# A change to a kernel

A Trainium2 kernel in raw Bass. Each change is traced through the code before it is run; then its result is given, and at the end why.

## The inputs

From the reference program:

~~~python
kernel_name = 'mk_conv_preact_d4_conv_nchw64_r2_9d4c15'
~~~

The reference program's inputs, by name, type and shape:

~~~text
x: float32 [2, 32, 64, 64]
L0_conv_conv_w: float32 [32, 32, 3, 3]
L0_conv_off_w: float32 [18, 32, 3, 3]
L0_conv_off_b: float32 [18]
L0_conv_mask_w: float32 [9, 32, 3, 3]
L0_conv_mask_b: float32 [9]
L0_conv_gamma: float32 [32]
L0_conv_beta: float32 [32]
L1_conv_weight: float32 [32, 32, 1, 1]
L1_conv_alpha_x: float32 []
L1_conv_alpha_w: float32 []
L2_conv_offset_w: float32 [18, 32, 3, 3]
L2_conv_offset_b: float32 [18]
L2_conv_deform_w: float32 [32, 32, 3, 3]
L2_conv_deform_b: float32 [32]
L3_conv_w1: float32 [32, 32]
L3_conv_b1: float32 [32]
L3_conv_w2: float32 [32, 32]
L3_conv_b2: float32 [32]
L3_conv_w3: float32 [32, 32]
L3_conv_b3: float32 [32]
~~~

## The kernel

This version passes the check below. Parts that the changes do not touch are left out, as marked.

~~~python
import concourse.bass as bass
from concourse import mybir
from contextlib import ExitStack
F32 = mybir.dt.float32
BF16 = mybir.dt.bfloat16
I32 = mybir.dt.int32
U32 = mybir.dt.uint32
ALU = mybir.AluOpType
ACT = mybir.ActivationFunctionType
AXIS_X = mybir.AxisListType.X
B, C, H, W = 2, 32, 64, 64
N = H * W
TAPS = 9
P = 128
TILES = N // P
GRID = H + 1
QPIX = -(-GRID * GRID // P) * P
QTILES = QPIX // P
BLK = 512
NBLK = N // BLK
CORNERS = 4
OFFS = 3 * TAPS
BN_EPS = 1e-5
GN_EPS = 1e-5
POOL_CONSTS = 10 + 12
DEFORMS = 2
SPLITS = 3
PAIRS = TILES // 2
KEY_PAIRS = TILES // 2
FIRST_MERGED = 6
MERGED = (PAIRS - FIRST_MERGED) // 2
CHUNKS = [3] * 4 + [2] * 10 + [0] * 2
SCORES, SUMS, FREE, SAMPLES = 0, 4, 5, 7
def build(nc, x, off_w, off_b, conv_w, gamma, beta, l1_w, l1_ax, l1_aw, off2_w, off2_b, conv2_w, conv2_b,
          w12, b12, w3, b3, out):
    ctx = ExitStack()
    with ctx:
        def sb(name, shape, dt=F32):
            return ctx.enter_context(nc.sbuf_tensor(name, shape, dt))
        def sem(name):
            return ctx.enter_context(nc.semaphore(name))
        quad_table = [[nc.dram_tensor(f"quad_table_{d}_{b}", [QPIX, CORNERS * C], F32, kind="Internal").ap()
                       for b in range(B)] for d in range(DEFORMS)]
        xs = sb("x_state", [C, B, N])
# ... lines 45 to 47 left out
        qa, ka, qb, kb = (att[:, s, :] for s in range(4))
# ... lines 49 to 52 left out
        g2 = sb("normed", [2 * C, N])
        scratch = sb("scratch", [P, 4096])
# ... lines 55 to 75 left out
        w3_sb = sb("w3_sb", [C + 1, 2 * C])
        stats = sb("stats", [C, B * NBLK, 6])
        eps = sb("eps", [C, 1])
        mv = sb("mv", [C, 16, 4])
        norm = sb("norm", [C, 16, 2])
        maxes = sb("maxes", [P, 4, NBLK])
        neg_max = sb("neg_max", [P, 3, 4])
        nm_parts = sb("nm_parts", [P, 4, SPLITS], BF16)
        psum = ctx.enter_context(nc.psum_tensor("psum", [P, 8, BLK], F32))
        def part(n, width, dt=F32):
            a = scratch[:, n:n + width]
            return a if dt == F32 else a.bitcast(dt)
        CO = TILES * TAPS * 2
        offs = part(0, TILES * OFFS)
        pos = part(864, CO)
        floor_i = part(864 + CO, CO, I32)
        floor_f = part(864 + 2 * CO, CO)
        above = part(864 + 3 * CO, CO)
        frac = part(864 + 3 * CO, 2 * CO).rearrange("p (t k c w) -> p t k c w", t=TILES, k=TAPS, c=2)
        att_sum = scratch[0:2 * C, 0:4 * BLK].rearrange("p (s n) -> p s n", s=4)
        f3 = [quads[:, b, 0:TILES * 2 * C].rearrange("p (t c) -> p t c", t=TILES) for b in range(B)]
        consts_loaded = sem("consts_loaded"); x_loaded = [sem(f"x_loaded_{b}") for b in range(B)]
        out_stored = sem("out_stored")
        pool_consts = sem("pool_consts"); ident_made = sem("ident_made"); bias_spread = sem("bias_spread")
        dve = sem("dve_chain")
        var_ready = sem("var_ready"); dev_ready = sem("dev_ready"); norm_ready = sem("norm_ready")
        quads_ready = sem("quads_ready"); convs = sem("convs_done"); offs_ready = sem("offs_ready")
        rows_turned = sem("rows_turned"); rows_copied = sem("rows_copied")
# ... lines 104 to 111 left out
        g3_ready = sem("g3_ready"); f_mm = sem("f_mm"); f_hi = sem("f_hi"); f_rem = sem("f_rem")
        f_parts = sem("f_parts"); spread = [sem(f"parts_spread_{b}") for b in range(B)]
        f3_mm = sem("f3_mm"); f3_ready = sem("f3_ready")
        chunk_scored = sem("chunk_scored"); maxed = sem("maxed"); nm_steps = sem("nm_steps")
        nm_ready = sem("nm_ready"); nm_mm = sem("nm_mm"); nm_rows = sem("nm_rows")
        scored = sem("scores_ready"); probs_ready = sem("probs_ready"); summed = sem("sums_done")
        sum_steps = sem("sum_steps"); x_final = sem("x_final")
        block = ctx.enter_context(nc.Block())
        SHIFTS = [(sy, sx, [(dy, dx) for dy in range(2) for dx in range(2)
                            if (dy == 1 or sy == 0) and (dx == 1 or sx == 0)]) for sy in range(2) for sx in range(2)]
        N_CONST = 16 * (9 * DEFORMS + 14)
        CHUNK_N = TILES // NBLK * NBLK
        NM_STEPS, SUM_STEPS = 5, 5
        def lin(n, scale=1, off=0):
            var, step, start = n
            if isinstance(var, int):
                return (var * step + start) * scale + off
            return var * (step * scale) + (start * scale + off)
        def wait(eng, semaphore, value):
            if not isinstance(value, int) or value > 0:
                eng.wait_ge(semaphore, value)
        def norm_at(stage, b):
            return [(0, 0), (0, 1), (0, B), (1, 0), (2, 0), (1, 1), (2, 1), (3, 0), (3, 1)].index((stage, b))
        def phase(d, b):
            return B * d + b
        def pair_of(i, step=1, start=0):
            return (i, step, start)
        def tile_no(d, b, pair, u):
            var, step, start = pair
            return (var, 2 * step, 2 * start + TILES * phase(d, b) + u)
        def merged_pair(j, t):
            var, step, start = j
            return (var, 2 * step, 2 * start + FIRST_MERGED + t // 2), t % 2
        def quad_write(op, q, d, b, on_scalar=False):
            dy, dx = q // 2, q % 2
            dst = quads[C * q:C * q + C, b, 0:GRID * GRID].rearrange("p (y x) -> p y x", x=GRID)
            dst = dst[:, 1 - dy:1 - dy + H, 1 - dx:1 - dx + W]
            src = xs[:, b, :].rearrange("p (y x) -> p y x", x=W)
            n = norm_at(2 * d, b)
            if on_scalar:
                return op(dst, src, ACT.Identity, scale=norm[:, n, 0:1], bias=norm[:, n, 1:2])
            return op(dst, src, norm[:, n, 0:1], norm[:, n, 1:2], ALU.mult, ALU.add)
        def signs(b):
            return y_all[C * 2:C * 3, b * N:(b + 1) * N]
        @block.sync
        def _(sp):
            for b in range(B):
                sp.dma_start(xs[:, b, :], x[b].rearrange("c h w -> c (h w)")).then_inc(x_loaded[b], 16)
            sp.wait_ge(pool_consts, 2)
            for d, w in enumerate((off_w, off2_w)):
# ... lines 162 to 185 left out
            for b in range(B):
                sp.wait_ge(f_parts, b + 1)
                if b:
                    sp.wait_ge(summed, KEY_PAIRS * NBLK * b)
                hi, mid, lo = (parts[:, s, :] for s in range(SPLITS))
                for dst, at, src in ((qa, 0, hi), (qa, 1, hi), (qa, 2, mid), (qa, 3, mid), (qb, 0, hi), (qb, 1, lo)):
                    sp.dma_start(dst[C * at:C * at + C, :], src[0:C, :]).then_inc(spread[b], 16)
                for dst, at, src in ((ka, 0, hi), (ka, 1, mid), (ka, 2, hi), (ka, 3, mid), (kb, 0, lo), (kb, 1, hi)):
                    sp.dma_start(dst[C * at:C * at + C, :], src[C:2 * C, :]).then_inc(spread[b], 16)
                sp.wait_ge(x_final, NBLK * (b + 1))
                sp.dma_start(out[b].rearrange("c h w -> c (h w)"), xs[:, b, :]).then_inc(out_stored, 16)
            sp.wait_ge(out_stored, 16 * B)
        @block.gpsimd
        def _(pool):
            made = [0]
            def const(ins):
                made[0] += 1
                ins.then_inc(pool_consts, 1)
                pool.wait_ge(pool_consts, made[0])
# ... lines 205 to 227 left out
            for d in range(DEFORMS):
                pool.wait_ge(norm_ready, norm_at(2 * d, 0) + 1)
                quad_write(pool.tensor_scalar, 3, d, 0).then_inc(quads_ready, 1)
                def gather(b, u):
                    for k in range(TAPS):
                        pool.indirect_dma_start(
                            out=gathered[:, u, k * CORNERS * C:(k + 1) * CORNERS * C], out_offset=None,
                            in_=quad_table[d][b],
                            in_offset=bass.IndirectOffsetOnAxis(ap=index_u[:, u, k:k + 1], axis=0),
                        ).then_inc(gathers[u], 16)
                for b in range(B):
# ... lines 239 to 243 left out
                    with pool.Fori(1 if b == 0 else 0, PAIRS) as i:
                        for u in range(2):
                            pool.wait_ge(samples, lin(tile_no(d, b, pair_of(i), u), 1, -1))
                            pool.nop(nofuse=True)
                            gather(b, u)
        @block.vector
        def _(v):
            count = [0]
            def step(ins):
                count[0] += 1
                ins.then_inc(dve, 1)
                v.wait_ge(dve, count[0])
            def normalise(n, tensor, gammas=None):
                for j, piece in enumerate(tensor):
                    last = v.bn_stats(stats[:, j, :], piece)
                step(last)
                v.bn_aggr(mv[:, n, 0:2], stats[:, 0:len(tensor), :]).then_inc(var_ready, 1)
                v.wait_ge(dev_ready, n + 1)
                if gammas is None:
                    step(v.reciprocal(norm[:, n, 0:1], mv[:, n, 2:3]))
                    v.scalar_tensor_tensor(norm[:, n, 1:2], mv[:, n, 0:1], -1.0, norm[:, n, 0:1],
                                           ALU.mult, ALU.mult).then_inc(norm_ready, 1)
                else:
                    step(v.reciprocal(mv[:, n, 3:4], mv[:, n, 2:3]))
                    step(v.tensor_tensor(norm[:, n, 0:1], mv[:, n, 3:4], gammas[0], ALU.mult))
                    step(v.scalar_tensor_tensor(norm[:, n, 1:2], mv[:, n, 0:1], -1.0, norm[:, n, 0:1],
                                                ALU.mult, ALU.mult))
                    v.tensor_tensor(norm[:, n, 1:2], norm[:, n, 1:2], gammas[1], ALU.add).then_inc(norm_ready, 1)
                v.wait_ge(norm_ready, n + 1)
            def pieces(t, b):
                return [t[:, b, BLK * j:BLK * j + BLK] for j in range(NBLK)]
            def two_quads(d, b):
                normalise(norm_at(2 * d, b), pieces(xs, b))
                for q in range(2):
                    quad_write(v.tensor_scalar, q, d, b).then_inc(quads_ready, 1)
            def offsets_of(d):
                width = OFFS - TAPS * d
                return offs[:, 0:TILES * width].rearrange("p (t c) -> p t c", c=width), width
            def corners(d, b):
                o, width = offsets_of(d)
                for h in range(2):
                    v.wait_ge(convs, 2 * phase(d, b) + h + 1)
                    last = v.tensor_tensor(
                        o[:, 16 * h:16 * h + 16, :],
                        psum[:, FREE + h, :].rearrange("p (t c) -> p t c", c=C)[:, :, 0:width],
                        off_b_all[:, d, None, 0:width].to_broadcast([P, 16, width]), ALU.add)
                last.then_inc(offs_ready, 1)
                v.wait_ge(offs_ready, phase(d, b) + 1)
                p4 = pos.rearrange("p (t k) -> p t k", t=TILES)
# ... lines 293 to 299 left out
            def indices(d, b):
# ... lines 301 to 314 left out
                                    ALU.mult)
                ff = floor_f.rearrange("p (t k c) -> p t k c", t=TILES, c=2)
                step(v.scalar_tensor_tensor(index_f[:, mine, :], ff[:, :, :, 0], float(GRID), ff[:, :, :, 1],
                                            ALU.mult, ALU.add))
                if b == 0:
                    v.tensor_copy(index_u[:, :, :], index_f[:, 0:2, :]).then_inc(index_ready, 1)
            def tile(d, b, pair, u):
                n = tile_no(d, b, pair, u)
                var, stp, start = pair
                v.wait_ge(gathers[u], lin((var, stp, start + PAIRS * phase(d, b)), 16 * TAPS, 16 * TAPS))
                nxt = lin((var, 2 * stp, 2 * start + TILES * b + u + 2))
                own = lin((var, 2 * stp, 2 * start + TILES * b + u))
                if isinstance(nxt, int):
                    rows, cols = slice(nxt, nxt + 1), slice(own, own + 1)
                else:
                    rows, cols = bass.ds(nxt, 1), bass.ds(own, 1)
                v.tensor_copy(index_u[:, u, :], index_f[:, rows, :].rearrange("p a k -> p (a k)"))
                wait(v, samples, lin(n))
                v.tensor_tensor(
                    weighted[:, :].rearrange("p (q k c) -> p k q c", q=CORNERS, c=C),
                    gathered[:, u, :].rearrange("p (k q c) -> p k q c", k=TAPS, q=CORNERS),
                    corner_w[:, cols, :].rearrange("p a (k q) -> p (a k) q", q=CORNERS)
                    [:, :, :, None].to_broadcast([P, TAPS, CORNERS, C]), ALU.mult).then_inc(tile_steps, 1)
                v.wait_ge(tile_steps, lin(n, 2, 1))
                half = 2 * TAPS * C
                v.tensor_tensor(weighted[:, 0:half], weighted[:, 0:half], weighted[:, half:2 * half], ALU.add)\
                    .then_inc(tile_steps, 1)
                v.wait_ge(tile_steps, lin(n, 2, 2))
                wait(v, turned, lin(n, 1, -1))
                v.tensor_tensor(sampled[:, u, :], weighted[:, 0:half // 2], weighted[:, half // 2:half], ALU.add)\
                    .then_inc(samples, 1)
            def finish(pair, u):
                v.wait_ge(outs, lin(tile_no(1, 1, pair, u), 1, 1))
                var, stp, start = pair
                at = lin((var, 2 * stp, 2 * start + u), P)
                here = slice(at, at + P) if isinstance(at, int) else bass.ds(at, P)
                v.scalar_tensor_tensor(xs[:, 1, here], psum[0:C, SAMPLES, 3 * P:4 * P], col[:, 2:3], xs[:, 1, here],
                                       ALU.add, ALU.add).then_inc(outs_read, 1)
            def do_pair(d, b, pair):
                for u in range(2):
                    tile(d, b, pair, u)
                    if (d, b) == (1, 1):
                        finish(pair, u)
            def pairs(d, b, beside):
                for i in range(len(beside)):
                    do_pair(d, b, pair_of(i))
                    for work in beside[i]:
                        work()
                if (d, b) != (1, 1):
                    with v.Fori(len(beside), PAIRS) as i:
                        do_pair(d, b, pair_of(i))
            def l1_normed(b):
                n = norm_at(1, b)
                normalise(n, pieces(xs, b))
                v.tensor_scalar(g2[0:C, :], xs[:, b, :], norm[:, n, 0:1], norm[:, n, 1:2], ALU.mult, ALU.add)\
                    .then_inc(l1_g, 1)
            def l1_sign_ste(b):
                v.wait_ge(l1_tanh, b + 1)
                th, sg = scratch[2 * C:3 * C, :], signs(b)
                step(v.tensor_tensor(sg, sg, th, ALU.subtract))
                v.tensor_tensor(g2[C:2 * C, :], sg, th, ALU.add).then_inc(l1_signs, 1)
            def l1_add_out(b):
                for j in range(NBLK):
                    v.wait_ge(l1_mm, NBLK * b + j + 1)
                    here = slice(BLK * j, BLK * j + BLK)
                    v.tensor_tensor(xs[:, b, here], xs[:, b, here], psum[0:C, FREE + j % 2, :], ALU.add)\
                        .then_inc(l1_add, 1)
                v.wait_ge(l1_add, NBLK * (b + 1))
            def l3_normed(b):
                if b == 0:
                    v.wait_ge(outs_read, TILES * phase(1, 1))
                    step(v.tensor_tensor(xs[:, b, :], xs[:, b, :], ys[:, b, :], ALU.add))
                    v.memset(g2[C:C + 1, :], 1.0)
                n = norm_at(3, b)
                normalise(n, pieces(xs, b))
                v.tensor_scalar(g2[0:C, :], xs[:, b, :], norm[:, n, 0:1], norm[:, n, 1:2], ALU.mult, ALU.add)\
                    .then_inc(g3_ready, 1)
            hi, mid, lo = (parts[:, s, :] for s in range(SPLITS))
            rem = scratch[0:2 * C, :]
            def l3_remainder(b):
                for j in range(NBLK):
                    here = slice(BLK * j, BLK * j + BLK)
                    v.wait_ge(f_hi, NBLK * b + j + 1)
                    v.tensor_tensor(rem[:, here], psum[0:2 * C, SCORES + j % 4, :], hi[:, here], ALU.subtract)\
                        .then_inc(f_rem, 1)
                v.wait_ge(f_rem, NBLK * (b + 1))
            def l3_parts(b):
                step(v.tensor_copy(mid, rem))
                v.tensor_tensor(lo, rem, mid, ALU.subtract).then_inc(f_parts, 1)
                if b == 0:
                    v.memset(kb[2 * C:2 * C + SPLITS, :], 1.0)
                for h in range(4):
                    v.wait_ge(f3_mm, 4 * b + h + 1)
                    v.tensor_copy(f3[b][:, 8 * h:8 * h + 8, :],
                                  psum[:, FREE + h % 2, :].rearrange("p (t c) -> p t c", t=8)).then_inc(f3_ready, 1)
            def queries(b, j, off=0):
                var, stp, start = j
                return (var, stp, start + NBLK * b + off)
            def largest(b, j, chunks):
                for c in chunks:
                    v.wait_ge(chunk_scored, lin(queries(b, j), CHUNK_N, c + 1))
                    v.reduce_max(maxes[:, c // NBLK, c % NBLK:c % NBLK + 1], psum[:, FREE + c % 2, :], AXIS_X)\
                        .then_inc(maxed, 1)
            def negated(b, j):
# ... lines 419 to 426 left out
                for k, op in enumerate(ops):
                    op().then_inc(nm_steps, 1)
                    v.wait_ge(nm_steps, lin(q, NM_STEPS, k + 1))
                v.tensor_tensor(nm_parts[:, :, 2], neg_max[:, 2, :], nm_parts[:, :, 1], ALU.subtract)\
                    .then_inc(nm_ready, 1)
            def maxima_row(b, j):
                v.wait_ge(nm_mm, lin(queries(b, j), 1, 1))
                at = lin(j, BLK)
                here = slice(at, at + BLK) if isinstance(at, int) else bass.ds(at, BLK)
                v.tensor_copy(qb[2 * C:2 * C + SPLITS, here], psum[2 * C:2 * C + SPLITS, FREE, :]).then_inc(nm_rows, 1)
            def sums(b, j):
                q = queries(b, j)
                v.wait_ge(summed, lin(q, KEY_PAIRS, KEY_PAIRS))
                v.tensor_copy(att_sum[:, 0, :], psum[2 * C:4 * C, SUMS, :]).then_inc(sum_steps, 1)
                v.wait_ge(sum_steps, lin(q, SUM_STEPS, 1))
                v.tensor_tensor(att_sum[:, 1, :], psum[0:2 * C, SUMS, :], att_sum[:, 0, :], ALU.add)\
                    .then_inc(sum_steps, 1)
                v.wait_ge(sum_steps, lin(q, SUM_STEPS, 2))
                v.reciprocal(att_sum[0:C, 2, :], att_sum[C:2 * C, 1, :]).then_inc(sum_steps, 1)
            def onto_x(b, j):
                q = queries(b, j)
                at = lin(j, BLK)
                here = slice(at, at + BLK) if isinstance(at, int) else bass.ds(at, BLK)
                v.wait_ge(sum_steps, lin(q, SUM_STEPS, 3))
                v.tensor_tensor(att_sum[0:C, 3, :], att_sum[0:C, 1, :], att_sum[0:C, 2, :], ALU.mult)\
                    .then_inc(sum_steps, 1)
                v.wait_ge(sum_steps, lin(q, SUM_STEPS, 4))
                v.tensor_tensor(att_sum[0:C, 2, :], att_sum[0:C, 3, :], g2[0:C, here], ALU.add).then_inc(sum_steps, 1)
                v.wait_ge(sum_steps, lin(q, SUM_STEPS, 5))
                v.tensor_tensor(xs[:, b, here], xs[:, b, here], att_sum[0:C, 2, :], ALU.add).then_inc(x_final, 1)
            def attend(b, j, first=False, last=False, tiles=False):
                var, stp, start = j
                nxt, prev = (var, stp, start + 1), (var, stp, start - 1)
                c = 0
                for s in range(KEY_PAIRS):
                    if not last:
                        largest(b, nxt, range(c, c + CHUNKS[s]))
                        c += CHUNKS[s]
                    if s == 0 and not first:
                        sums(b, prev)
                    if s == 2 and not first:
                        onto_x(b, prev)
                    if tiles and s % 4 == 0:
                        tile(1, 1, *merged_pair(j, s // 4))
                    if tiles and s % 4 == 3:
                        finish(*merged_pair(j, s // 4))
                    if s == KEY_PAIRS - 2 and not last:
                        negated(b, nxt)
                    if s == KEY_PAIRS - 1 and not last:
                        maxima_row(b, nxt)
            def attention(b):
                joint = MERGED if b == 0 else 0
                attend(b, (0, 0, 0), first=True, tiles=joint > 0)
                if joint:
                    with v.Fori(1, joint) as j:
                        attend(b, (j, 1, 0), tiles=True)
                with v.Fori(max(joint, 1), NBLK - 1) as j:
                    attend(b, (j, 1, 0))
                attend(b, (0, 0, NBLK - 1), last=True)
                sums(b, (0, 0, NBLK - 1))
                onto_x(b, (0, 0, NBLK - 1))
                v.wait_ge(x_final, NBLK * (b + 1))
            v.wait_ge(bias_spread, 1)
            step(v.tensor_copy(off_b_all[:, :, :].rearrange("p d c -> p (d c)")[:, 0:OFFS + 2 * TAPS],
                               psum[:, SAMPLES, 0:OFFS + 2 * TAPS]))
            v.wait_ge(x_loaded[0], 16)
            v.wait_ge(pool_consts, POOL_CONSTS)
# ... lines 494 to 531 left out
        def _(act):
            act.wait_ge(pool_consts, 5)
            def deviation(n):
                act.wait_ge(var_ready, n + 1)
                act.activation(mv[:, n, 2:3], mv[:, n, 1:2], ACT.Sqrt, bias=eps[:, :]).then_inc(dev_ready, 1)
            def other_quads(d, b):
                n = norm_at(2 * d, b)
                deviation(n)
                act.wait_ge(norm_ready, n + 1)
                for q in (2, 3) if b else (2,):
                    quad_write(act.activation, q, d, b, on_scalar=True).then_inc(quads_ready, 1)
            def masks(b):
                act.wait_ge(offs_ready, b + 1)
                o = offs[:, 0:TILES * OFFS].rearrange("p (t c) -> p t c", c=OFFS)[:, :, 2 * TAPS:]
                act.activation(o, o, ACT.Sigmoid).then_inc(mask_ready, 1)
            def rows(d, b):
                ph = phase(d, b)
                if ph:
                    act.wait_ge(rows_stored[(ph - 1) // B][(ph - 1) % B], 48)
                for g in range(9):
                    act.wait_ge(rows_turned, 9 * ph + g + 1)
                    m = min(4, QTILES - 4 * g)
                    act.activation(quad_rows[:, 4 * g:4 * g + m, :].rearrange("p t e -> p (t e)"),
                                   psum[:, SCORES + (9 * ph + g) % 2, 0:m * P], ACT.Identity).then_inc(rows_copied, 1)
            def tile(d, b, pair, u):
                n = tile_no(d, b, pair, u)
                act.wait_ge(turned, lin(n, 1, 1))
                act.activation(vals[:, u, :], psum[0:3 * C, SAMPLES, 0:3 * P], ACT.Identity).then_inc(vals_ready, 1)
            def finish(d, b, pair, u):
                n = tile_no(d, b, pair, u)
                act.wait_ge(outs, lin(n, 1, 1))
                var, stp, start = pair
                at = lin((var, 2 * stp, 2 * start + u), P)
                here = slice(at, at + P) if isinstance(at, int) else bass.ds(at, P)
                bias = {} if d == 0 else {"bias": col[:, 2:3]}
                act.activation(ys[:, b, here], psum[0:C, SAMPLES, 3 * P:4 * P], ACT.Identity, **bias)\
                    .then_inc(outs_read, 1)
            def do_pair(d, b, pair):
                for u in range(2):
                    tile(d, b, pair, u)
                    if (d, b) != (1, 1):
                        finish(d, b, pair, u)
            def pairs(d, b, beside):
                for i in range(len(beside)):
                    do_pair(d, b, pair_of(i))
                    for work in beside[i]:
                        work()
                if (d, b) != (1, 1):
                    act.preload_act_table(ACT.Identity)
                    with act.Fori(len(beside), PAIRS) as i:
                        do_pair(d, b, pair_of(i))
            def l1_tanh_and_sign(b):
                act.wait_ge(l1_g, b + 1)
                if b:
                    act.wait_ge(l1_signs, b)
                act.activation(scratch[2 * C:3 * C, :], g2[0:C, :], ACT.Tanh, scale=alpha[:, 0:1])
                act.activation(signs(b), g2[0:C, :], ACT.Sign).then_inc(l1_tanh, 1)
            def l3_high(b):
                act.wait_ge(rows_stored[DEFORMS - 1][B - 1], 48)
                if b:
                    act.wait_ge(spread[b - 1], 16 * 12)
                for j in range(NBLK):
                    act.wait_ge(f_mm, NBLK * b + j + 1)
                    act.activation(parts[:, 0, BLK * j:BLK * j + BLK], psum[0:2 * C, SCORES + j % 4, :], ACT.Identity)\
                        .then_inc(f_hi, 1)
            def attend(b, j, tiles=False):
                var, stp, start = j
                for s in range(KEY_PAIRS):
                    n = (var, KEY_PAIRS * stp, KEY_PAIRS * (start + NBLK * b) + s)
                    act.wait_ge(scored, lin(n, 1, 1))
                    wait(act, summed, lin(n, 1, -1))
                    act.activation(probs[:, s % 2, :],
                                   psum[:, SCORES + 2 * (s % 2):SCORES + 2 * (s % 2) + 2, :]
                                   .rearrange("p a n -> p (a n)"), ACT.Exp).then_inc(probs_ready, 1)
                    if tiles and s % 4 == 1:
                        tile(1, 1, *merged_pair(j, s // 4))
            def attention(b):
                joint = MERGED if b == 0 else 0
                act.preload_act_table(ACT.Exp)
                attend(b, (0, 0, 0), tiles=joint > 0)
                if joint:
                    with act.Fori(1, joint) as j:
                        attend(b, (j, 1, 0), tiles=True)
                with act.Fori(max(joint, 1), NBLK - 1) as j:
                    attend(b, (j, 1, 0))
                attend(b, (0, 0, NBLK - 1))
            other_quads(0, 0)
            masks(0)
            rows(0, 0)
            pairs(0, 0, [[lambda: other_quads(0, 1)], [], [], [lambda: masks(1), lambda: rows(0, 1)], []])
            pairs(0, 1, [])
            n = norm_at(0, B)
            deviation(n)
# ... lines 625 to 642 left out
        def _(pe):
# ... lines 644 to 646 left out
            pe.matmul(psum[:, SAMPLES, 0:OFFS + 2 * TAPS], ones[0:1, :],
                      off_b_row[:, :, :].rearrange("p d c -> p (d c)")[:, 0:OFFS + 2 * TAPS],
                      start=True, stop=True).then_inc(bias_spread, 1)
            def offsets(d, b, h):
                ph = phase(d, b)
                width = OFFS - TAPS * d
                pe.wait_ge(quads_ready, 4 * (ph + 1))
                wait(pe, offs_ready, ph)
                for y in range(32 * h, 32 * h + 32):
                    t, half = y // 2, y % 2
                    dst = psum[64 * half:64 * half + 64, FREE + h, C * (t % 16):C * (t % 16) + width]
                    for s, (sy, sx, _) in enumerate(SHIFTS):
                        f = (y + sy) * GRID + sx
                        last = pe.matmul(dst, quads[:, b, f:f + W], off_w_sb[d][:, s, :],
                                         start=s == 0, stop=s == 3)
                last.then_inc(convs, 1)
            def rows(d, b):
                ph = phase(d, b)
                for g in range(9):
                    wait(pe, rows_copied, 9 * ph + g - 1)
                    for t in range(4 * g, min(4 * g + 4, QTILES)):
                        last = pe.transpose(psum[:, SCORES + (9 * ph + g) % 2, P * (t - 4 * g):P * (t - 4 * g) + P],
                                            quads[:, b, P * t:P * t + P], ident[:, :])
                    last.then_inc(rows_turned, 1)
            def turn(d, b, pair, u):
                n = tile_no(d, b, pair, u)
                pe.wait_ge(samples, lin(n, 1, 1))
                wait(pe, outs_read, lin(n))
                for g in range(3):
                    last = pe.transpose(psum[0:3 * C, SAMPLES, P * g:P * g + P],
                                        sampled[:, u, 3 * C * g:3 * C * g + 3 * C], ident[:, :])
                last.then_inc(turned, 1)
            def convolve(d, b, pair, u):
                n = tile_no(d, b, pair, u)
                pe.wait_ge(vals_ready, lin(n, 1, 1))
                for g in range(3):
                    last = pe.matmul(psum[0:C, SAMPLES, 3 * P:4 * P], conv_w_sb[d][:, g, :],
                                     vals[:, u, P * g:P * g + P], start=g == 0, stop=g == 2)
                last.then_inc(outs, 1)
            def do_pair(d, b, pair):
                for u in range(2):
                    turn(d, b, pair, u)
                    convolve(d, b, pair, u)
            def pairs(d, b, beside):
                for i in range(len(beside)):
                    do_pair(d, b, pair_of(i))
                    for work in beside[i]:
                        work()
                if (d, b) != (1, 1):
                    with pe.Fori(len(beside), PAIRS) as i:
                        do_pair(d, b, pair_of(i))
            def l1_products(b):
                pe.wait_ge(l1w_ready, 1)
                pe.wait_ge(l1_signs, b + 1)
                for j in range(NBLK):
                    wait(pe, l1_add, NBLK * b + j - 1)
                    pe.matmul(psum[0:C, FREE + j % 2, :], l1_sb[:, :], g2[:, BLK * j:BLK * j + BLK],
                              start=True, stop=True).then_inc(l1_mm, 1)
            def l3_projections(b):
                pe.wait_ge(g3_ready, b + 1)
                pe.wait_ge(rows_copied, 9 * 2 * B)
                for j in range(NBLK):
                    if j >= 4:
                        pe.wait_ge(f_rem, NBLK * b + j - 3)
                    pe.matmul(psum[0:2 * C, SCORES + j % 4, :], w12_sb[:, :], g2[0:C + 1, BLK * j:BLK * j + BLK],
                              start=True, stop=True).then_inc(f_mm, 1)
            def l3_values(b):
                for h in range(4):
                    wait(pe, f3_ready, 4 * b + h - 1)
                    for t in range(8):
                        m = 8 * h + t
                        last = pe.matmul(psum[:, FREE + h % 2, 2 * C * t:2 * C * (t + 1)],
                                         g2[0:C + 1, P * m:P * m + P], w3_sb[:, :], start=True, stop=True)
                    last.then_inc(f3_mm, 1)
            def score_chunks(b, j, chunks):
                var, stp, start = j
                n = (var, stp * CHUNK_N, (start + NBLK * b) * CHUNK_N)
                for c in chunks:
                    wait(pe, maxed, lin(n, 1, c - 1))
                    at = lin((var, 4 * stp, 4 * start + c // NBLK), P)
                    tile_of_q = slice(at, at + P) if isinstance(at, int) else bass.ds(at, P)
                    pe.matmul(psum[:, FREE + c % 2, :], qa[:, tile_of_q],
                              ka[:, BLK * (c % NBLK):BLK * (c % NBLK) + BLK], start=True, stop=True)\
                        .then_inc(chunk_scored, 1)
            def turn_maxima(b, j):
                var, stp, start = j
                pe.wait_ge(nm_ready, lin((var, stp, start + NBLK * b), 1, 1))
                for t in range(4):
                    last = pe.matmul(psum[2 * C:2 * C + SPLITS, FREE, P * t:P * t + P], nm_parts[:, t, :],
                                     ident_h[:, :], start=True, stop=True)
                last.then_inc(nm_mm, 1)
            def weigh(b, j, s):
                var, stp, start = j
                n = (var, KEY_PAIRS * stp, KEY_PAIRS * (start + NBLK * b) + s)
                pe.wait_ge(probs_ready, lin(n, 1, 1))
                for h in range(2):
                    last = pe.matmul(psum[2 * C * h:2 * C * h + 2 * C, SUMS, :], f3[b][:, 2 * s + h, :],
                                     probs[:, s % 2, BLK * h:BLK * h + BLK], start=s == 0, stop=s == KEY_PAIRS - 1)
                last.then_inc(summed, 1)
            def attend(b, j, first=False, last=False, tiles=False):
                var, stp, start = j
                nxt, prev = (var, stp, start + 1), (var, stp, start - 1)
                at = lin(j, BLK)
                here = slice(at, at + BLK) if isinstance(at, int) else bass.ds(at, BLK)
                rows_b = 2 * C + SPLITS
                pe.wait_ge(nm_rows, lin((var, stp, start + NBLK * b), 1, 1))
                c = 0
                for s in range(KEY_PAIRS):
                    n = (var, KEY_PAIRS * stp, KEY_PAIRS * (start + NBLK * b) + s)
                    wait(pe, probs_ready, lin(n, 1, -1))
                    for h in range(2):
                        keys = slice(P * (2 * s + h), P * (2 * s + h) + P)
                        dst = psum[:, SCORES + 2 * (s % 2) + h, :]
                        pe.matmul(dst, ka[:, keys], qa[:, here], start=True, stop=False)
                        done = pe.matmul(dst, kb[0:rows_b, keys], qb[0:rows_b, here], start=False, stop=True)
                    done.then_inc(scored, 1)
                    if s:
                        if s == 1:
                            wait(pe, sum_steps, lin((var, stp, start + NBLK * b), SUM_STEPS, 2 - SUM_STEPS))
                        weigh(b, j, s - 1)
                    elif not first:
                        weigh(b, prev, KEY_PAIRS - 1)
                    if not last:
                        score_chunks(b, nxt, range(c, c + CHUNKS[s]))
                        c += CHUNKS[s]
                    if tiles and s % 4 == 1:
                        turn(1, 1, *merged_pair(j, s // 4))
                    if tiles and s % 4 == 3:
                        convolve(1, 1, *merged_pair(j, s // 4))
                    if s == KEY_PAIRS - 1 and not last:
                        turn_maxima(b, nxt)
            def attention(b):
                joint = MERGED if b == 0 else 0
                attend(b, (0, 0, 0), first=True, tiles=joint > 0)
                if joint:
                    with pe.Fori(1, joint) as j:
                        attend(b, (j, 1, 0), tiles=True)
                with pe.Fori(max(joint, 1), NBLK - 1) as j:
                    attend(b, (j, 1, 0))
                attend(b, (0, 0, NBLK - 1), last=True)
                weigh(b, (0, 0, NBLK - 1), KEY_PAIRS - 1)
# ... lines 788 to 812 left out
def kernel(**inputs):
# ... lines 814 to 835 left out
    for name, v in arrays.items():
        v = np.ascontiguousarray(v)
        fed[f"in_{name}"] = v
        args.append(nc.dram_tensor(f"in_{name}", v.shape, mybir.dt.from_np(v.dtype), kind="ExternalInput").ap())
    args.append(nc.dram_tensor("out_x", (B, C, H, W), F32, kind="ExternalOutput").ap())
# ... lines 841 to 844 left out
~~~

## The check

Each version is built for the chip and then run in the instruction-level simulator with its race detector on. The run must end, and the outputs must be finite and agree with the reference within bounds. A version can fail by a data race, a semaphore race, a deadlock, NaN or inf, wrong values, a read of memory that it has not written, or a refusal by the build. The simulator fills memory that was never written with NaN and refuses most reads of bytes that still belong to an earlier tile.

## Change 1, to the kernel above

~~~diff
--- before.py
+++ after.py
@@ -29,7 +29,10 @@
 KEY_PAIRS = TILES // 2
 FIRST_MERGED = 6
 MERGED = (PAIRS - FIRST_MERGED) // 2
-CHUNKS = [3] * 4 + [2] * 10 + [0] * 2
+CHUNKS = [2] * 8 + [3] * 4 + [2] * 2 + [0] * 2
+MERGED_CHUNKS = [2, 2, 3, 3, 1, 2, 3, 3, 1, 2, 3, 3, 2, 2, 0, 0]
+SUM_AT = [1, 2, 3, 4, 5, 6, 7]
+MERGED_SUM_AT = [2, 3, 6, 7, 10, 11, 14]
 SCORES, SUMS, FREE, SAMPLES = 0, 4, 5, 7
 def build(nc, x, off_w, off_b, conv_w, gamma, beta, l1_w, l1_ax, l1_aw, off2_w, off2_b, conv2_w, conv2_b,
           w12, b12, w3, b3, out):
@@ -79,6 +82,7 @@
         mv = sb("mv", [C, 16, 4])
         norm = sb("norm", [C, 16, 2])
         maxes = sb("maxes", [P, 4, NBLK])
+        one_more = sb("one_more", [C, B])
         neg_max = sb("neg_max", [P, 3, 4])
         nm_parts = sb("nm_parts", [P, 4, SPLITS], BF16)
         psum = ctx.enter_context(nc.psum_tensor("psum", [P, 8, BLK], F32))
@@ -93,6 +97,7 @@
         above = part(864 + 3 * CO, CO)
         frac = part(864 + 3 * CO, 2 * CO).rearrange("p (t k c w) -> p t k c w", t=TILES, k=TAPS, c=2)
         att_sum = scratch[0:2 * C, 0:4 * BLK].rearrange("p (s n) -> p s n", s=4)
+        att_halves = scratch[:, 4 * BLK:5 * BLK]
         f3 = [quads[:, b, 0:TILES * 2 * C].rearrange("p (t c) -> p t c", t=TILES) for b in range(B)]
         consts_loaded = sem("consts_loaded"); x_loaded = [sem(f"x_loaded_{b}") for b in range(B)]
         out_stored = sem("out_stored")
@@ -115,13 +120,14 @@
         chunk_scored = sem("chunk_scored"); maxed = sem("maxed"); nm_steps = sem("nm_steps")
         nm_ready = sem("nm_ready"); nm_mm = sem("nm_mm"); nm_rows = sem("nm_rows")
         scored = sem("scores_ready"); probs_ready = sem("probs_ready"); summed = sem("sums_done")
-        sum_steps = sem("sum_steps"); x_final = sem("x_final")
+        sums_copied = sem("sums_copied"); sum_steps = sem("sum_steps"); residuals = sem("residuals_added")
+        x_final = sem("x_final")
         block = ctx.enter_context(nc.Block())
         SHIFTS = [(sy, sx, [(dy, dx) for dy in range(2) for dx in range(2)
                             if (dy == 1 or sy == 0) and (dx == 1 or sx == 0)]) for sy in range(2) for sx in range(2)]
         N_CONST = 16 * (9 * DEFORMS + 14)
         CHUNK_N = TILES // NBLK * NBLK
-        NM_STEPS, SUM_STEPS = 5, 5
+        NM_STEPS, SUM_STEPS = 5, 7
         def lin(n, scale=1, off=0):
             var, step, start = n
             if isinstance(var, int):
@@ -318,7 +324,7 @@
                                             ALU.mult, ALU.add))
                 if b == 0:
                     v.tensor_copy(index_u[:, :, :], index_f[:, 0:2, :]).then_inc(index_ready, 1)
-            def tile(d, b, pair, u):
+            def weight_corners(d, b, pair, u):
                 n = tile_no(d, b, pair, u)
                 var, stp, start = pair
                 v.wait_ge(gathers[u], lin((var, stp, start + PAIRS * phase(d, b)), 16 * TAPS, 16 * TAPS))
@@ -335,6 +341,8 @@
                     gathered[:, u, :].rearrange("p (k q c) -> p k q c", k=TAPS, q=CORNERS),
                     corner_w[:, cols, :].rearrange("p a (k q) -> p (a k) q", q=CORNERS)
                     [:, :, :, None].to_broadcast([P, TAPS, CORNERS, C]), ALU.mult).then_inc(tile_steps, 1)
+            def sum_corners(d, b, pair, u):
+                n = tile_no(d, b, pair, u)
                 v.wait_ge(tile_steps, lin(n, 2, 1))
                 half = 2 * TAPS * C
                 v.tensor_tensor(weighted[:, 0:half], weighted[:, 0:half], weighted[:, half:2 * half], ALU.add)\
@@ -352,7 +360,8 @@
                                        ALU.add, ALU.add).then_inc(outs_read, 1)
             def do_pair(d, b, pair):
                 for u in range(2):
-                    tile(d, b, pair, u)
+                    weight_corners(d, b, pair, u)
+                    sum_corners(d, b, pair, u)
                     if (d, b) == (1, 1):
                         finish(pair, u)
             def pairs(d, b, beside):
@@ -387,6 +396,7 @@
                     v.memset(g2[C:C + 1, :], 1.0)
                 n = norm_at(3, b)
                 normalise(n, pieces(xs, b))
+                v.tensor_scalar(one_more[:, b:b + 1], norm[:, n, 0:1], 1.0, None, ALU.add)
                 v.tensor_scalar(g2[0:C, :], xs[:, b, :], norm[:, n, 0:1], norm[:, n, 1:2], ALU.mult, ALU.add)\
                     .then_inc(g3_ready, 1)
             hi, mid, lo = (parts[:, s, :] for s in range(SPLITS))
@@ -434,40 +444,41 @@
                 at = lin(j, BLK)
                 here = slice(at, at + BLK) if isinstance(at, int) else bass.ds(at, BLK)
                 v.tensor_copy(qb[2 * C:2 * C + SPLITS, here], psum[2 * C:2 * C + SPLITS, FREE, :]).then_inc(nm_rows, 1)
-            def sums(b, j):
+            def sum_part(b, j, k):
                 q = queries(b, j)
-                v.wait_ge(summed, lin(q, KEY_PAIRS, KEY_PAIRS))
-                v.tensor_copy(att_sum[:, 0, :], psum[2 * C:4 * C, SUMS, :]).then_inc(sum_steps, 1)
-                v.wait_ge(sum_steps, lin(q, SUM_STEPS, 1))
-                v.tensor_tensor(att_sum[:, 1, :], psum[0:2 * C, SUMS, :], att_sum[:, 0, :], ALU.add)\
-                    .then_inc(sum_steps, 1)
-                v.wait_ge(sum_steps, lin(q, SUM_STEPS, 2))
-                v.reciprocal(att_sum[0:C, 2, :], att_sum[C:2 * C, 1, :]).then_inc(sum_steps, 1)
-            def onto_x(b, j):
-                q = queries(b, j)
-                at = lin(j, BLK)
-                here = slice(at, at + BLK) if isinstance(at, int) else bass.ds(at, BLK)
-                v.wait_ge(sum_steps, lin(q, SUM_STEPS, 3))
-                v.tensor_tensor(att_sum[0:C, 3, :], att_sum[0:C, 1, :], att_sum[0:C, 2, :], ALU.mult)\
-                    .then_inc(sum_steps, 1)
-                v.wait_ge(sum_steps, lin(q, SUM_STEPS, 4))
-                v.tensor_tensor(att_sum[0:C, 2, :], att_sum[0:C, 3, :], g2[0:C, here], ALU.add).then_inc(sum_steps, 1)
-                v.wait_ge(sum_steps, lin(q, SUM_STEPS, 5))
-                v.tensor_tensor(xs[:, b, here], xs[:, b, here], att_sum[0:C, 2, :], ALU.add).then_inc(x_final, 1)
+                total, inverse, quotient = att_sum[:, 1, :], att_sum[0:C, 2, :], att_sum[0:C, 3, :]
+                if k == 0:
+                    v.wait_ge(sums_copied, lin(q, 1, 1))
+                    v.tensor_copy(att_sum[:, 0, :], att_halves[2 * C:4 * C, :]).then_inc(sum_steps, 1)
+                    v.wait_ge(sum_steps, lin(q, SUM_STEPS, 1))
+                    v.tensor_tensor(total, att_halves[0:2 * C, :], att_sum[:, 0, :], ALU.add).then_inc(sum_steps, 1)
+                    v.wait_ge(sum_steps, lin(q, SUM_STEPS, 2))
+                elif k <= 4:
+                    part_of = slice(P * (k - 1), P * k)
+                    v.reciprocal(inverse[:, part_of], att_sum[C:2 * C, 1, part_of]).then_inc(sum_steps, 1)
+                elif k == 5:
+                    v.wait_ge(sum_steps, lin(q, SUM_STEPS, 6))
+                    v.tensor_tensor(quotient, total[0:C, :], inverse, ALU.mult).then_inc(sum_steps, 1)
+                else:
+                    v.wait_ge(sum_steps, lin(q, SUM_STEPS, 7))
+                    at = lin(j, BLK)
+                    here = slice(at, at + BLK) if isinstance(at, int) else bass.ds(at, BLK)
+                    v.tensor_tensor(xs[:, b, here], xs[:, b, here], quotient, ALU.add).then_inc(x_final, 1)
             def attend(b, j, first=False, last=False, tiles=False):
                 var, stp, start = j
                 nxt, prev = (var, stp, start + 1), (var, stp, start - 1)
                 c = 0
                 for s in range(KEY_PAIRS):
                     if not last:
-                        largest(b, nxt, range(c, c + CHUNKS[s]))
-                        c += CHUNKS[s]
-                    if s == 0 and not first:
-                        sums(b, prev)
-                    if s == 2 and not first:
-                        onto_x(b, prev)
+                        m = (MERGED_CHUNKS if tiles else CHUNKS)[s]
+                        largest(b, nxt, range(c, c + m))
+                        c += m
+                    if s in (MERGED_SUM_AT if tiles else SUM_AT) and not first:
+                        sum_part(b, prev, (MERGED_SUM_AT if tiles else SUM_AT).index(s))
                     if tiles and s % 4 == 0:
-                        tile(1, 1, *merged_pair(j, s // 4))
+                        weight_corners(1, 1, *merged_pair(j, s // 4))
+                    if tiles and s % 4 == 1:
+                        sum_corners(1, 1, *merged_pair(j, s // 4))
                     if tiles and s % 4 == 3:
                         finish(*merged_pair(j, s // 4))
                     if s == KEY_PAIRS - 2 and not last:
@@ -476,6 +487,7 @@
                         maxima_row(b, nxt)
             def attention(b):
                 joint = MERGED if b == 0 else 0
+                v.wait_ge(residuals, b + 1)
                 attend(b, (0, 0, 0), first=True, tiles=joint > 0)
                 if joint:
                     with v.Fori(1, joint) as j:
@@ -483,8 +495,8 @@
                 with v.Fori(max(joint, 1), NBLK - 1) as j:
                     attend(b, (j, 1, 0))
                 attend(b, (0, 0, NBLK - 1), last=True)
-                sums(b, (0, 0, NBLK - 1))
-                onto_x(b, (0, 0, NBLK - 1))
+                for k in range(len(SUM_AT)):
+                    sum_part(b, (0, 0, NBLK - 1), k)
                 v.wait_ge(x_final, NBLK * (b + 1))
             v.wait_ge(bias_spread, 1)
             step(v.tensor_copy(off_b_all[:, :, :].rearrange("p d c -> p (d c)")[:, 0:OFFS + 2 * TAPS],
@@ -594,7 +606,14 @@
                     act.wait_ge(f_mm, NBLK * b + j + 1)
                     act.activation(parts[:, 0, BLK * j:BLK * j + BLK], psum[0:2 * C, SCORES + j % 4, :], ACT.Identity)\
                         .then_inc(f_hi, 1)
-            def attend(b, j, tiles=False):
+                act.wait_ge(g3_ready, b + 1)
+                act.activation(xs[:, b, :], xs[:, b, :], ACT.Identity, scale=one_more[:, b:b + 1],
+                               bias=norm[:, norm_at(3, b), 1:2]).then_inc(residuals, 1)
+            def copy_sums(b, j):
+                var, stp, start = j
+                act.wait_ge(summed, lin((var, stp, start + NBLK * b), KEY_PAIRS, KEY_PAIRS))
+                act.activation(att_halves, psum[:, SUMS, :], ACT.Identity).then_inc(sums_copied, 1)
+            def attend(b, j, first=False, tiles=False):
                 var, stp, start = j
                 for s in range(KEY_PAIRS):
                     n = (var, KEY_PAIRS * stp, KEY_PAIRS * (start + NBLK * b) + s)
@@ -603,18 +622,22 @@
                     act.activation(probs[:, s % 2, :],
                                    psum[:, SCORES + 2 * (s % 2):SCORES + 2 * (s % 2) + 2, :]
                                    .rearrange("p a n -> p (a n)"), ACT.Exp).then_inc(probs_ready, 1)
-                    if tiles and s % 4 == 1:
+                    if s == 0 and not first:
+                        copy_sums(b, (var, stp, start - 1))
+                    if tiles and s % 4 == 2:
                         tile(1, 1, *merged_pair(j, s // 4))
             def attention(b):
                 joint = MERGED if b == 0 else 0
                 act.preload_act_table(ACT.Exp)
-                attend(b, (0, 0, 0), tiles=joint > 0)
+                attend(b, (0, 0, 0), first=True, tiles=joint > 0)
                 if joint:
                     with act.Fori(1, joint) as j:
                         attend(b, (j, 1, 0), tiles=True)
                 with act.Fori(max(joint, 1), NBLK - 1) as j:
                     attend(b, (j, 1, 0))
                 attend(b, (0, 0, NBLK - 1))
+                act.wait_ge(sum_steps, SUM_STEPS * (NBLK * (b + 1) - 2) + 2)
+                copy_sums(b, (0, 0, NBLK - 1))
             other_quads(0, 0)
             masks(0)
             rows(0, 0)
@@ -749,32 +772,37 @@
                 at = lin(j, BLK)
                 here = slice(at, at + BLK) if isinstance(at, int) else bass.ds(at, BLK)
                 rows_b = 2 * C + SPLITS
-                pe.wait_ge(nm_rows, lin((var, stp, start + NBLK * b), 1, 1))
                 c = 0
                 for s in range(KEY_PAIRS):
                     n = (var, KEY_PAIRS * stp, KEY_PAIRS * (start + NBLK * b) + s)
                     wait(pe, probs_ready, lin(n, 1, -1))
+                    keys = [slice(P * (2 * s + h), P * (2 * s + h) + P) for h in range(2)]
+                    dst = [psum[:, SCORES + 2 * (s % 2) + h, :] for h in range(2)]
                     for h in range(2):
-                        keys = slice(P * (2 * s + h), P * (2 * s + h) + P)
-                        dst = psum[:, SCORES + 2 * (s % 2) + h, :]
-                        pe.matmul(dst, ka[:, keys], qa[:, here], start=True, stop=False)
-                        done = pe.matmul(dst, kb[0:rows_b, keys], qb[0:rows_b, here], start=False, stop=True)
+                        pe.matmul(dst[h], ka[:, keys[h]], qa[:, here], start=True, stop=False)
+                    if s == 0:
+                        pe.wait_ge(nm_rows, lin((var, stp, start + NBLK * b), 1, 1))
+                    for h in range(2):
+                        done = pe.matmul(dst[h], kb[0:rows_b, keys[h]], qb[0:rows_b, here], start=False, stop=True)
                     done.then_inc(scored, 1)
+                    if s == KEY_PAIRS - 1 and not last:
+                        turn_maxima(b, nxt)
+                    m = 0 if last else (MERGED_CHUNKS if tiles else CHUNKS)[s]
+                    if m:
+                        score_chunks(b, nxt, range(c, c + 1))
                     if s:
                         if s == 1:
-                            wait(pe, sum_steps, lin((var, stp, start + NBLK * b), SUM_STEPS, 2 - SUM_STEPS))
+                            wait(pe, sums_copied, lin((var, stp, start + NBLK * b)))
                         weigh(b, j, s - 1)
                     elif not first:
                         weigh(b, prev, KEY_PAIRS - 1)
-                    if not last:
-                        score_chunks(b, nxt, range(c, c + CHUNKS[s]))
-                        c += CHUNKS[s]
-                    if tiles and s % 4 == 1:
+                    if m:
+                        score_chunks(b, nxt, range(c + 1, c + m))
+                    c += m
+                    if tiles and s % 4 == 2:
                         turn(1, 1, *merged_pair(j, s // 4))
                     if tiles and s % 4 == 3:
                         convolve(1, 1, *merged_pair(j, s // 4))
-                    if s == KEY_PAIRS - 1 and not last:
-                        turn_maxima(b, nxt)
             def attention(b):
                 joint = MERGED if b == 0 else 0
                 attend(b, (0, 0, 0), first=True, tiles=joint > 0)
~~~

### Trace

1. Hunks in order.
- `CHUNKS` is reordered; `MERGED_CHUNKS`, `SUM_AT`, `MERGED_SUM_AT` are new.
- New SBUF `one_more` [32, 2]; `att_halves` = `scratch[:, 2048:2560]`.
- New semaphores `sums_copied`, `residuals`; `SUM_STEPS` 5 to 7.
- Vector `tile` splits into `weight_corners` and `sum_corners`.
- `l3_normed` writes `one_more`.
- `sums` and `onto_x` become `sum_part`, which reads `att_halves`, no longer bank SUMS or `g2`.
- Vector `attend` is rescheduled; `attention` waits on `residuals`.
- Scalar `l3_high` rewrites `xs[:, b, :]`; `copy_sums` reads bank SUMS; scalar `tile` moves to s%4==2; a final wait on `sum_steps`.
- PE `attend`: matmuls regrouped, `nm_rows` wait moved, `turn_maxima` earlier, chunks split round `weigh`, `sums_copied` wait, `turn` at s%4==2.

2. Counts. `CHUNKS` sums to 16+12+4 = 32; `MERGED_CHUNKS` to 10+9+9+4 = 32; `CHUNK_N` = 32. `sum_part` increments `sum_steps` 2 (k=0) + 4 (k=1..4) + 1 (k=5) = 7, matching `SUM_STEPS`. For q=0 the waits are 1, 2, 6, 7; for q=15 they are 106, 107, 111, 112. Each is the full count of increments issued so far. The reciprocal slices cover 4×128 = 512 columns.

3. Arithmetic. Old result: x + quotient + g2, with g2 = x·r + s. New: x·(1+r) + s from the scalar engine, then + quotient. These agree up to rounding.

4. `one_more`: is the scalar read ordered after the vector write? `v.tensor_scalar(one_more[:, b:b + 1], ...)` carries no increment. The next vector instruction carries `.then_inc(g3_ready, 1)`, and the scalar engine has `act.wait_ge(g3_ready, b + 1)`. The Trainium skill, "PSUM — Partial Sum Buffer", calls the VectorE queue strict FIFO and says an engine-attached update fires on completion; the order rests on that. Its input `norm` is covered by `v.wait_ge(norm_ready, n + 1)` at the end of `normalise`. The same `g3_ready` wait orders the in-place `xs` rewrite after the vector reads of `xs`, and `v.wait_ge(residuals, b + 1)` orders it before `sum_part` k=6.

5. `xs[:, 1, :]` and `finish(pair, u)`. The merged tiles run in `attention(0)`. `l3_high(1)` waits `g3_ready` ≥ 2, raised by `l3_normed(1)`, whose statistics need those writes. The call order lies in left-out lines and is not traced.

6. Bank SUMS. `copy_sums` for q waits `summed` ≥ 16q+16. PE's next `start=True` write is `weigh(b, j, 0)` at s==1, behind `sums_copied` ≥ q', where q' = q+1 counts exactly the copies of blocks 0..q. For q'=0 the wait is skipped. For q'=8 it needs the final `copy_sums(0, 7)`, the eighth increment. Both directions are closed by waits.

7. `att_halves` against earlier users of `scratch`. `rem = scratch[0:64, :]` spans columns 2048:2560. The first copy follows `summed`, hence `scored`, hence the `spread` DMAs behind `f_parts`, which `l3_parts` raises on its last read of `rem`. The write precedes the first read through `v.wait_ge(sums_copied, lin(q, 1, 1))`.

8. `att_halves`, write after read. Vector k=0 of block q reads it during block q+1 (s=1, or s=2 when merged). The scalar engine overwrites it in `copy_sums(q+1)` at s=0 of block q+2, and `copy_sums` has no wait on `sum_steps`. Is there a chain? With q=0: the overwrite comes after `act.wait_ge(scored, 33)`. That increment sits on the `kb`/`qb` matmul, behind `pe.wait_ge(nm_rows, 3)`. `nm_rows` reaches 3 in `maxima_row` at s=15 of vector block 1, issued after `v.wait_ge(sum_steps, 2)` at the end of k=0. So both reads completed. The chain holds for q up to 5. For q=5 the overwrite at block 7, s=0 follows `nm_rows` ≥ 8 from vector block 6.

9. The last block has no `maxima_row`, so the copy of block 7 needs another line. `act.wait_ge(sum_steps, SUM_STEPS * (NBLK * (b + 1) - 2) + 2)` is 44 for b=0: block 6's second increment (42+2). For b=1 it is 100 = 98+2, block 14's. For the step from b=0 to b=1, block 7's reads precede `v.wait_ge(x_final, 8)`, and the next copy follows `nm_rows` ≥ 10. This is ordered.

10. `att_sum` reuse. k=0 of q+1 writes slots 0 and 1; their last readers in q are covered by waits 7q+2, 7q+6, 7q+7. `quotient` is read by k=6 (`x_final`) and rewritten at k=5 of q+1 on the same FIFO queue, after several waits on later vector instructions. In the epilogue k=0..6 run back to back with the same waits.

11. Operands. `tensor_tensor(total, att_halves[0:64], att_sum[:, 0, :])` has both SBUF inputs at partition 0; so do k=5 and k=6. The copy from `att_halves[64:128]` has one input and a disjoint output; its 64-partition shift is the one the old PSUM copy made. The activation's scale and bias are [32,1] fp32 SBUF pointers.

12. Regrouped score matmuls. `dst[0]` and `dst[1]` are different banks (0,1 or 2,3), so the second `start=True` clears no bit of the first group. The `qa` matmuls now run ahead of the `nm_rows` wait, but they touch neither `qb` nor FREE, and `wait(pe, probs_ready, lin(n, 1, -1))` still frees the banks.

13. Bank FREE. Chunk c still waits `maxed` ≥ c−1, the reduction of chunk c−2 in the same bank. `turn_maxima` waits `nm_ready`, raised after `negated`, and all 32 chunks are issued by s=13. Chunk 0 of the next block is issued after the `nm_rows` wait at s==0, so `maxima_row` has finished reading bank 5.

14. Deadlock, plain block. Vector s=1 waits `sums_copied`, which needs `summed` from PE's `weigh(prev, 15)` at s=0. Before it PE issues chunk 0, needing only `maxed` of the previous block. PE at s=15: `turn_maxima` needs `negated` at vector s=14, which needs chunks only. PE s=0 next needs `maxima_row`, which follows. No cycle forms.

15. Deadlock, merged block, tile t=0. Vector: `weight_corners` s=0, `sum_corners` s=1 (`samples`), `sum_part` k=0 at s=2, `finish` s=3. PE: `turn` at the end of s=2 needs `samples` and `outs_read` of the previous tile (vector s=15 of the previous block). Scalar `tile` at s=2 needs `turned`, after exp 2; PE s=3 needs only `probs_ready` through exp 1, `weigh(j, 2)` needs exp 2, `convolve` needs `vals_ready`. Vector `finish` comes after the s=3 chunks 7..9, which PE issues before `convolve`. PE s=4 chunk 10 needs `maxed` ≥ 9, done in vector s=3. Tiles at s=4, 8, 12 repeat this; the last finishes at s=15 before `maxima_row`, while PE `convolve` at s=15 follows `turn_maxima` and needs nothing from it. Bank SAMPLES stays serial: turn, scalar read, convolve, finish.

16. Forecast. Counts agree, no cycle appears, and the arithmetic is equivalent. The riskiest new access is the overwrite of `att_halves` in `copy_sums`, closed by `pe.wait_ge(nm_rows, ...)` through `scored`, and for the last block by the new `act.wait_ge(sum_steps, ...)`. A lesser risk is the read of `one_more`, ordered only by the neighbour's `g3_ready`. The version should pass.

Verdict before the run: it passes the check (chance of passing: 66 in 100).

### Result

The version passed the check.

## Why change 1 passed

A near version failed with a data race:

~~~text
RaceCondition: Single-core race (core 0)
WRITE(scratch) without proper synchronization with prior op READ(scratch) which is DVE instruction #1119, but this WRITE is only synchronized with DVE instructions through #1117.
Prior Instruction I-2326 : DVE TensorTensor wait:S[sum_steps]>=43 out=[dt.float32@scratch_set+512:[[4096, 64], [1, 512]]] in=[dt.float32@scratch_set+2048:[[4096, 64], [1, 512]], dt.float32@scratch_set:[[4096, 64], [1, 512]]] op=AluOpType.add  update:S[sum_steps]++1
[cut]
~~~

From that version to this one:

~~~diff
--- before.py
+++ after.py
@@ -637,4 +637,5 @@
                     attend(b, (j, 1, 0))
                 attend(b, (0, 0, NBLK - 1))
+                act.wait_ge(sum_steps, SUM_STEPS * (NBLK * (b + 1) - 2) + 2)
                 copy_sums(b, (0, 0, NBLK - 1))
             other_quads(0, 0)
~~~

The new buffer `att_halves` has one slot: the scalar engine fills it in `copy_sums`, and `sum_part` k=0 reads it twice on the vector engine. The rule comes from the code and the message: when one compute engine overwrites bytes that another has read, with no barrier between, the write needs a wait chain that covers that engine's last earlier read. In-loop copies get the chain through `scored`, behind `pe.wait_ge(nm_rows, ...)`, which `maxima_row` raises after `v.wait_ge(sum_steps, lin(q, SUM_STEPS, 2))`. The last block runs with `last=True`, has no `maxima_row`, and its copy follows only `summed`.

The added `act.wait_ge(sum_steps, SUM_STEPS * (NBLK * (b + 1) - 2) + 2)` closes it: 7·6+2 = 44 for b=0, 7·14+2 = 100 for b=1. The near version lacked it. Its message names a prior DVE TensorTensor with `wait:S[sum_steps]>=43`, reading `scratch_set+2048` and writing `scratch_set+512`: the add into `total` for q=6 (7·6+1 = 43), whose own increment is the 44th. The write was synchronized only through #1117, short of #1119. The writer is cut from the message; the diff points to the final `copy_sums(b, (0, 0, NBLK - 1))` of b=0, since the one added line stands directly before it and waits for 44, the increment of that add.

The earlier kernel read bank SUMS directly, guarded by PE's `sum_steps` wait, so this hazard is new with the change. The chip was not run.

The trace in hindsight. Steps 8 and 9 decided it: step 8 found the `nm_rows` chain for in-loop copies, and step 9 saw it missing for the last block and computed 44 and 100, which fits the message's wait of 43. Step 15 overstates when it says PE at s=3 needs only `probs_ready`: chunks 7..9 also wait on `maxed` (6, 7 and 8 within the block), which the vector engine raises at s=2 and s=3 before `finish`, so no cycle forms. Step 5 left the order of `finish` and `l3_normed(1)` to left-out lines; step 7's `spread` wait on PE is also not printed; step 11 closed the 64-partition shift on the old copy. The pass settles these in the simulator only, along with the doubt in step 4 over `one_more` being ordered by the neighbour's `g3_ready`.

To carry over. When a single-slot staging buffer is added between two engines and its reuse is ordered only by an indirect chain, trace that chain for the peeled last trip, where flags such as `last=True` drop links, and check that a wait covers the last read's increment.
